# A change to a kernel

A Trainium2 kernel in raw Bass. Each change is traced through the code before it is run; then its result is given, and at the end why.

## The inputs

From the reference program:

~~~python
kernel_name = 'mk_gnn_ffn_d2_gnn_r8_d1d545'
~~~

The reference program's inputs, by name, type and shape:

~~~text
x: float32 [1024, 512]
src: int32 [17408]
dst: int32 [17408]
L0_gnn_Wq: float32 [512, 512]
L0_gnn_bq: float32 [512]
L0_gnn_Wk: float32 [512, 512]
L0_gnn_bk: float32 [512]
L0_gnn_Wv: float32 [512, 512]
L0_gnn_bv: float32 [512]
L0_ffn_gate_w: float32 [512, 8]
L0_ffn_gate_b: float32 [8]
L0_ffn_w1: float32 [8, 512, 256]
L0_ffn_b1: float32 [8, 256]
L0_ffn_w2: float32 [8, 256, 512]
L0_ffn_b2: float32 [8, 512]
L1_gnn_W1: float32 [512, 1024]
L1_gnn_b1: float32 [1024]
L1_gnn_W2: float32 [1024, 512]
L1_gnn_b2: float32 [512]
L1_gnn_eps: float32 [1]
L1_ffn_Wq: float32 [512, 512]
L1_ffn_bq: float32 [512]
L1_ffn_Wk: float32 [512, 512]
L1_ffn_bk: float32 [512]
L1_ffn_Wv: float32 [512, 512]
L1_ffn_bv: float32 [512]
L1_ffn_Wo: float32 [512, 512]
L1_ffn_bo: float32 [512]
L1_ffn_g1: float32 [512]
L1_ffn_beta1: float32 [512]
L1_ffn_g2: float32 [512]
L1_ffn_beta2: float32 [512]
L1_ffn_Wg: float32 [512, 8]
L1_ffn_bg: float32 [8]
L1_ffn_W1: float32 [8, 512, 256]
L1_ffn_b1: float32 [8, 256]
L1_ffn_W2: float32 [8, 256, 512]
L1_ffn_b2: float32 [8, 512]
~~~

## The kernel

This version passes the check below. Parts that the changes do not touch are left out, as marked.

~~~python
import concourse.bass as bass
from concourse import mybir
F32 = mybir.dt.float32
F32R = mybir.dt.float32r
F16 = mybir.dt.float16
I32 = mybir.dt.int32
U32 = mybir.dt.uint32
ALU = mybir.AluOpType
ACT = mybir.ActivationFunctionType
X_AXIS = mybir.AxisListType.X
Copy, Identity = ACT.Copy, ACT.Identity
P = 128
def ds(i, n=1):
    return bass.ds(i, n)
def build(nc, a, out, ctx):
# ... lines 16 to 20 left out
    NEXP, _, HID = a["L0_ffn_w1"].shape
# ... lines 22 to 43 left out
    ident = const("ident", [P, P], F32)
# ... lines 45 to 195 left out
    PS = nc.alloc_psum_tensor("PS", [P, 8, 512], F32)
# ... lines 197 to 214 left out
    def stage_semaphores(stage, names, **rings):
        one = {n: sem(f"{stage}_{n}") for n in names.split()}
        more = {n: [sem(f"{stage}_{n}{i}") for i in range(k)] for n, k in rings.items()}
# ... lines 218 to 253 left out
    def _(sp):
# ... lines 255 to 394 left out
    def _(gp):
# ... lines 396 to 399 left out
        gp.memset(ident[:, :], 0.0).then_inc(setup, 1)
# ... lines 401 to 414 left out
        gp.affine_select(out=ident[:, :], in_=ident[:, :], compare_op=ALU.not_equal, fill=1.0,
# ... lines 416 to 508 left out
    def _(act):
# ... lines 510 to 557 left out
        for t in range(NT):
            act.wait_ge(Q0["s_ps"], t + 1)
            copy(SR[:, t, :], banks((4, 0)[t % 2]), Q0["s_done"], scale=-D ** -0.5)
            for _ in range(min(2, QUADS - stepped[0])):
# ... lines 562 to 698 left out
        def q_hi(hp, half, bank=7):
# ... lines 700 to 704 left out
        def k_hi(hp, half, bank=7):
# ... lines 706 to 710 left out
        def v_copy(hp, half, bank=7):
            act.wait_ge(B["v_ps"], 2 * hp + half + 1)
            copy(VF[:, half, :], PS[:, bank, :], B["v_f"])
        def v_hi(hp, half, bank=7):
# ... lines 715 to 769 left out
    def _(v):
# ... lines 771 to 814 left out
        sort(v.tensor_tensor(in_tile[:, :, :], tile_f[:, :].unsqueeze(1).to_broadcast(per_tile),
                             blocks16[:, 0:NT].unsqueeze(2).to_broadcast(per_tile), ALU.is_equal))
# ... lines 817 to 841 left out
        sort(v.tensor_tensor(seen, seen, tile_base[:, :].unsqueeze(2).to_broadcast(per_tile), ALU.add))
# ... lines 843 to 852 left out
        def lanes():
# ... lines 854 to 857 left out
            for j in range(4):
                c = 4 * q + j
                got = v.scalar_tensor_tensor(out=edge_lanes[:, q % 2, j, :, :], in0=lanes1[:, :].unsqueeze(1).to_broadcast([P, 2, P]),
                                             scalar=edge_lane[:, c:c + 1], in1=edge_vals[:, c, :].unsqueeze(2).to_broadcast([P, 2, P]),
# ... lines 862 to 893 left out
        sort(v.tensor_tensor(tile_past[:, :, :], tile_end[:, :].unsqueeze(1).to_broadcast(per_block),
                             blocks16[:, 0:EDGE_BLOCKS].unsqueeze(2).to_broadcast(per_block), ALU.is_le))
# ... lines 896 to 898 left out
        v.tensor_tensor(X[:, :, :], X[:, :, :], row0[:, :].unsqueeze(1).to_broadcast([P, NT, D]), ALU.add).then_inc(Q0["bias"], 1)
# ... lines 900 to 955 left out
        def moe(turn, which, acc):
# ... lines 957 to 962 left out
            def weights_lo(n):
                for _ in range(n):
# ... lines 965 to 975 left out
            own(v.tensor_tensor(gtmp[:, :, :], lg[:, :, 1, :],
                            gbias[:, which, :].unsqueeze(1).to_broadcast([P, NT, NEXP]), ALU.add))
# ... lines 978 to 980 left out
            def wide(t):
                return t.unsqueeze(2).to_broadcast([P, NT, NEXP])
# ... lines 983 to 994 left out
            mine = gtmp[:, :, :].unsqueeze(3).to_broadcast(shape)
            other = gtmp[:, :, :].unsqueeze(2).to_broadcast(shape)
# ... lines 997 to 999 left out
            own(v.tensor_tensor(cmp4[:, 1], cmp4[:, 1], lower[:, :, :].unsqueeze(1).to_broadcast(shape), ALU.mult))
# ... lines 1001 to 1022 left out
            step(v.tensor_tensor(over[:, :, :], total.unsqueeze(2).to_broadcast([P, NEXP, NEXP]),
                                 edges128[:, 0:NEXP].unsqueeze(1).to_broadcast([P, NEXP, NEXP]), ALU.is_gt))
# ... lines 1025 to 1027 left out
            step(v.scalar_tensor_tensor(out=position[:, :, :], in0=block_start[:, :].unsqueeze(1).to_broadcast([P, NT, NEXP]),
# ... lines 1029 to 1036 left out
            step(v.tensor_tensor(reached[:, 0:KN, 0:nb + 1], places.unsqueeze(2).to_broadcast([P, KN, nb + 1]),
                                 edges128[:, 0:nb + 1].unsqueeze(1).to_broadcast([P, KN, nb + 1]), ALU.is_gt))
# ... lines 1039 to 1042 left out
            step(v.tensor_tensor(column_of[:, 0:KN, 0:nb], inside[:, 0:KN, 0:nb],
                                 token1[:, 0:K_, :].rearrange("p k t -> p (k t)").unsqueeze(2).to_broadcast([P, KN, nb]), ALU.mult))
            for c in range(K_):
                r = slice(c * NT, (c + 1) * NT)
                v.tensor_tensor(lane_of[:, r, :], lane[:, r].unsqueeze(2).to_broadcast([P, NT, P]),
                                lanes16[:, :].unsqueeze(1).to_broadcast([P, NT, P]), ALU.is_equal).then_inc(M["routed"], 1)
            step(v.scalar_tensor_tensor(out=past[:, 0:nb, :], in0=block_end[:, :].unsqueeze(1).to_broadcast([P, nb, NEXP]),
                                        scalar=float(P), in1=edges128[:, 0:nb].unsqueeze(2).to_broadcast([P, nb, NEXP]),
# ... lines 1051 to 1147 left out
        def diagonal(t):
            v.wait_ge(G["c_in"][t % 2], 16 * (t // 2) + 16)
            c = CG[:, t % 2, t * P:(t + 1) * P]
            v.scalar_tensor_tensor(out=c, in0=ident[:, :], scalar=eps1[:, 1:2], in1=c,
# ... lines 1152 to 1162 left out
        v.tensor_tensor(XN[:, :, :], XN[:, :, :], row0[:, :].unsqueeze(1).to_broadcast([P, NT, D]), ALU.add).then_inc(G["featsum"], 1)
# ... lines 1164 to 1185 left out
        v.tensor_tensor(XN[:, :, :], XN[:, :, :], row0[:, :].unsqueeze(1).to_broadcast([P, NT, D]), ALU.add).then_inc(B["bq"], 1)
        v.wait_ge(B["bq"], 4)
        def q_lo(hp, half, bank=7):
# ... lines 1189 to 1193 left out
        def k_lo(hp, half, bank=7):
# ... lines 1195 to 1199 left out
        def v_lo(hp, half, bank=7):
# ... lines 1201 to 1223 left out
        def output(hp, t, bank=7):
# ... lines 1225 to 1283 left out
    def _(pe):
        def transposes(turn, src, ready, before):
            for t in range(NT):
# ... lines 1287 to 1289 left out
                for k in range(KT):
                    got = pe.transpose(PS[:, t % 4, k * P:(k + 1) * P], src[:, t, k * P:(k + 1) * P], ident[:, :])
# ... lines 1292 to 1325 left out
                if k == KT - 1:
                    got.then_inc(Q0["ps"], 1)
                if i >= 2 and k % 2:
                    move_edges()
        pe.wait_ge(w_ready, 12)
        for par in range(2):
            pe.wait_ge(Q0["lo"][par], 4)
        for t in range(NT):
            if t >= 4:
                pe.wait_ge(Q0["v_done"], t - 3)
            q = slice(t * P, (t + 1) * P)
            for k in range(KT):
                got = three_pass(pe, [PS[:, t % 4, :]], XTH[:, k, q], XTL[:, k, q], [WH[:, 4 + k, :]], [WL[:, 4 + k, :]],
                                 k == 0, k == KT - 1)
                if k == KT - 1:
                    got.then_inc(Q0["v_ps"], 1)
                if k % 2:
                    move_edges()
        for t in range(NT):
            if t >= 2:
                pe.wait_ge(Q0["s_done"], t - 1)
            elif t == 1:
                pe.wait_ge(Q0["v_done"], NT - 2)
            q = slice(t * P, (t + 1) * P)
            for k in range(KT):
                got = three_pass(pe, two_banks((4, 0)[t % 2]), QH[:, k, q], QL[:, k, q], halves(KH, k), halves(KL, k),
                                 k == 0, k == KT - 1)
                if k == KT - 1:
                    got.then_inc(Q0["s_ps"], 1)
                if k % 2 and moved[0] < QUADS:
                    move_edges()
        tiles = [pe.alloc_register(f"tile{j}") for j in range(24)]
        pe.wait_ge(rows_ready, 1)
        pe.wait_ge(sort_dve, SORTS[1] + 5)
        pe.wait_ge(Q0["v_done"], NT)
        for r in range(2):
            for t in range(NT):
                if r:
                    pe.wait_ge((counted_act, counted_dve)[t % 2], t // 2 + 1)
                elif t == 0:
                    pe.wait_ge(Q0["s_done"], NT)
                pe.matmul(PS[:, t, :], count_rows[:, EDGE_BLOCKS - 1, :], columns16[:, 0:HALF], start=True, stop=True)
            for g in range(COUNT_GROUPS):
                if g % 6 == 0:
                    pe.load(tiles, block_tile[0:1, 4 * g:4 * g + 24])
                    held = [pe.snap(q, min_val=0, max_val=NT - 1) for q in tiles]
                pe.wait_ge(columns_ready, COUNT_GROUPS * r + g + 1)
                for j in range(4):
                    b = 4 * g + j
                    got = pe.matmul(PS[:, ds(held[b % 24]), :].rearrange("p a n -> p (a n)"), count_rows[:, b, :],
                                    count_columns[:, (COUNT_GROUPS * r + g) % 2, j, :], start=False, stop=False,
                                    skip_group_check=True)
                got.then_inc(columns_used, 1)
        for q in tiles:
            pe.free_register(q)
        def p_transposes(half, par):
            t = 2 * half + par
            pe.wait_ge(A["exp"], t + 1)
            if t >= 2:
                pe.wait_ge(A["t_lo"], t - 1)
            for k in range(NT):
                got = pe.transpose(banks(4 + 2 * par)[:, k * P:(k + 1) * P], PR[:, par, k * P:(k + 1) * P], ident[:, :])
            got.then_inc(A["t_ps"], 1)
        def values(half, par):
            t = 2 * half + par
            pe.wait_ge(A["t_lo"], t + 1)
            if t >= 2:
                pe.wait_ge(A["done"], t - 1)
            for k in range(NT):
                got = three_pass(pe, [PS[:, par, :]], PTH[:, par, k * P:(k + 1) * P], PTL[:, par, k * P:(k + 1) * P],
                                 [VH[:, k, :]], [VL[:, k, :]], k == 0, k == NT - 1)
            got.then_inc(A["av_ps"], 1)
        pe.wait_ge(counted_act, NT)
        pe.wait_ge(counted_dve, NT)
        p_transposes(0, 0)
        for i in range(NT // 2 - 1):
            p_transposes(i, 1)
            values(i, 0)
            p_transposes(i + 1, 0)
            values(i, 1)
# ... lines 1406 to 1412 stand in the diff
                pe.wait_ge(gw_ready, 1)
            for half in range(2):
                q = slice(half * HALF, (half + 1) * HALF)
                o = PS[0:2 * NEXP, 4 + half, :]
                for k in range(KT):
                    both, hi = gws[:, which, k, :], gws[:, which, k, 0:NEXP]
                    if k:
                        pe.matmul(o[0:NEXP, :], hi, LTL[:, k, q], start=False, stop=False)
                    got = pe.matmul(o, both, LTH[:, k, q], start=k == 0, stop=k == KT - 1)
                    if not k:
                        pe.matmul(o[0:NEXP, :], hi, LTL[:, k, q], start=False, stop=False)
                got.then_inc(M["lg_ps"], 1)
            for t in range(NT):
                pe.wait_ge(M["gt"], 3 * which + t // 4 + 1)
# ... lines 1427 to 1432 stand in the diff
                pe.matmul(PS[:, 2, 0:NT * NEXP], lhs[:, :], picked[:, (NT - 1 - j) * NEXP:(2 * NT - 1 - j) * NEXP],
                          start=j == 0, stop=j == NT - 1)
            for t in range(NT):
# ... lines 1436 to 1441 stand in the diff
                if i % NT == 0:
                    pe.wait_ge(M["routed"], routed(which, f"lanes{i // NT}"))
                got = pe.matmul(PS[:, 3, 0:nb], lane_of[:, i, :], column_of[:, i, 0:nb], start=i == 0, stop=i == K_ * NT - 1)
            got.then_inc(M["route_ps"], 1)
            pe.wait_ge(M["routed"], routed(which, "experts"))
            held = [pe.alloc_register(f"expert{which}_{b}") for b in range(nb)]
# ... lines 1448 to 1453 stand in the diff
                pe.wait_ge(M["rows_in"][g % 3], 16 * (g // 3) + 16)
                for k in range(KT):
                    got = pe.transpose(PS[:, g % 2, k * P:(k + 1) * P], BX[:, g % 3, k * P:(k + 1) * P], ident[:, :])
                got.then_inc(M["x_ps"], 1)
            def hidden(b):
                g = first + b
                if b == 0:
                    pe.wait_ge(M["w_lo"], sum(POOL_LO[:which + 1]))
                    pe.wait_ge(M["w_lo_dve"], lows + NEXP - POOL_LO[which])
                pe.wait_ge(M["x_lo"], g + 1)
                e = ds(experts[b])
                for k in range(KT):
                    w_hi_ = W1H[:, e, k, :].rearrange("p a n -> p (a n)")
                    w_lo_ = W1L[:, e, k, :].rearrange("p a n -> p (a n)")
                    got = three_pass(pe, [PS[:, 2 + g % 2, 0:HID]], BTH[:, g % 2, k, :], BTL[:, g % 2, k, :], [w_hi_], [w_lo_],
                                     k == 0, k == KT - 1)
                got.then_inc(M["h_ps"], 1)
            def hidden_transposed(b):
                g = first + b
                pe.wait_ge(M["gelu"], g + 1)
                for k in range(HB):
                    got = pe.transpose(PS[:, 4 + g % 2, k * P:(k + 1) * P], BH[:, g % 2, k * P:(k + 1) * P], ident[:, :])
                got.then_inc(M["t_ps"], 1)
            def out_rows(b):
                g = first + b
                if b == 0:
                    pe.wait_ge(M["w_lo_dve"], lows + 2 * NEXP - POOL_LO[which])
                pe.wait_ge(M["t_lo"], g + 1)
                if g >= 2:
                    pe.wait_ge(M["y_sb"], g - 1)
                e = ds(experts[b])
                for k in range(HB):
                    w_hi_ = W2H[:, e, k, :].rearrange("p a n -> p (a n)")
                    w_lo_ = W2L[:, e, k, :].rearrange("p a n -> p (a n)")
                    got = three_pass(pe, [PS[:, 6 + g % 2, :]], BHH[:, g % 2, k, :], BHL[:, g % 2, k, :], [w_hi_], [w_lo_],
                                     k == 0, k == HB - 1)
                got.then_inc(M["y_ps"], 1)
            rows_transposed(0)
            rows_transposed(1)
            hidden(0)
            for b in range(nb):
                hidden_transposed(b)
                if b + 2 < nb:
                    rows_transposed(b + 2)
                if b + 1 < nb:
                    hidden(b + 1)
                out_rows(b)
            pe.wait_ge(M["gates"], which + 1)
            for t in range(NT):
                got = pe.transpose(PS[0:NEXP, 4 + t // 4, (t % 4) * P:(t % 4 + 1) * P], gates[:, t, :], ident[:, :])
            got.then_inc(M["gt_ps"], 1)
            pe.wait_ge(M["gt"], 3 * which + 3)
            pe.wait_ge(M["y_sb"], first + nb)
            for t in range(NT):
                pe.matmul(PS[:, (4 + t) % 8, :], gatesT[0:NEXP, t * P:(t + 1) * P], b2[:, which, :],
                          start=True, stop=True).then_inc(M["g_ps"], 1)
        moe(1, 0, LN["xn"], NT)
        for t in range(NT):
            pe.wait_ge(G["lo"], t + 1)
            pe.wait_ge(G["clo"], t + 1)
            ch = [CGH[:, t % 2, h * HALF:(h + 1) * HALF] for h in range(2)]
            cl = [CGL[:, t % 2, h * HALF:(h + 1) * HALF] for h in range(2)]
            for k in range(KT):
                got = three_pass(pe, two_banks(2 * k), XNH[:, t, k * P:(k + 1) * P], XNL[:, t, k * P:(k + 1) * P],
                                 ch, cl, t == 0, t == NT - 1)
            got.then_inc(G["ps"], 1)
        pe.wait_ge(G["rt_lo"], KT)
        for g in range(2):
            for n in range(4):
                pe.wait_ge(w_ready, U_GNN + 8 * g + n + 1)
                if 4 * g + n >= 2:
                    pe.wait_ge(G["relu"], 4 * g + n - 1)
                columns(2 * (n % 2), n).then_inc(G["h_ps"], 1)
            pe.wait_ge(w_ready, U_GNN + 8 * g + 8)
            pe.wait_ge(G["ml"], 4 * g + 4)
            for t in range(NT):
                if NT * g + t >= 4:
                    pe.wait_ge(G["yfree"], NT * g + t - 3)
                for n in range(4):
                    got = three_pass(pe, [PS[:, 4 + t % 4, :]], MH[:, n, t * P:(t + 1) * P], ML[:, n, t * P:(t + 1) * P],
# ... lines 1534 to 1542 left out
        def project_k(hp, half, bank=7):
            pe.wait_ge(w_ready, U_ATT + 4 * hp + 1)
            project(0, half, bank).then_inc(B["k_ps"], 1)
        def project_q(hp, half, bank=7):
            pe.wait_ge(w_ready, U_ATT + 4 * hp + 2)
            project(1, half, bank).then_inc(B["q_ps"], 1)
        def project_v(hp, half, bank=7):
            pe.wait_ge(w_ready, U_ATT + 4 * hp + 3)
            project(2, half, bank).then_inc(B["v_ps"], 1)
        def transpose_v(hp, half, bank=7):
            pe.wait_ge(B["v_f"], 2 * hp + half + 1)
            for t in range(4):
                got = pe.transpose(PS[:, bank, t * P:(t + 1) * P], VF[:, half, t * P:(t + 1) * P], ident[:, :])
# ... lines 1556 to 1571 left out
        def head_transposes(i):
            pe.wait_ge(B["norm"], i + 1)
            for half in range(2):
                if i:
                    pe.wait_ge(B["t_lo"][half], i)
                for k in range(4):
                    c = 4 * half + k
                    got = pe.transpose(PS[:, 4 + half, k * P:(k + 1) * P], AP_[:, i % 4, c * P:(c + 1) * P], ident[:, :])
# ... lines 1580 to 1595 left out
        def output(hp, t, bank=7):
# ... lines 1597 to 1701 left out
~~~

## The check

Each version is built for the chip and then run in the instruction-level simulator with its race detector on. The run must end, and the outputs must be finite and agree with the reference within bounds. A version can fail by a data race, a semaphore race, a deadlock, NaN or inf, wrong values, a read of memory that it has not written, or a refusal by the build. The simulator fills memory that was never written with NaN and refuses most reads of bytes that still belong to an earlier tile. The race detector takes semaphore waits and drains, with what follows from them, as order. Queue order serves between TensorE's matmuls and transposes, except in the row-tile case below; on another engine it does not order a compute instruction's write after an earlier compute instruction's read, whatever the distance. It also counts as data races, when nothing orders them, two engines on one PSUM bank and 32-partition quadrant, reads included; two matmuls from different row tiles of one tiling mode into one bank and quadrant; and two Pool instructions in which different Q7 cores both read or both write the same 16 partitions, the cores being counted from each operand's start partition. A wait on an engine's compute instruction covers its earlier compute instructions. Most reads of SBUF or PSUM bytes last written under another tensor's name are refused, padding included.

## Change 1, to the kernel above

~~~diff
--- before.py
+++ after.py
@@ -1406,7 +1406,11 @@
         p_transposes(NT // 2 - 1, 1)
         values(NT // 2 - 1, 0)
         values(NT // 2 - 1, 1)
+        def keep_busy(n):
+            for _ in range(n):
+                pe.matmul(PS[:, 0, :], ident[:, :], ident[:, :].unsqueeze(1).to_broadcast([P, 4, P]), start=True, stop=True)
         def moe(turn, which, ready, before):
+            keep_busy(3)
             transposes(turn, XN, ready, before)
             pe.wait_ge(TR["done"], NT * (turn + 1))
             if which == 0:
@@ -1427,6 +1431,7 @@
                 got = pe.transpose(PS[:, 7, t * 2 * NEXP:(t + 1) * 2 * NEXP], gatesT[:, t * P:(t + 1) * P],
                                    ident[0:2 * NEXP, 0:2 * NEXP])
             got.then_inc(M["gt_ps"], 1)
+            keep_busy(4 if which == 0 else 2)
             pe.wait_ge(M["routed"], routed(which, "picked"))
             for j in range(NT):
                 lhs = ones16 if j else before16
@@ -1436,6 +1441,7 @@
                 got = pe.matmul(PS[:, 2, NT * NEXP:(NT + 1) * NEXP], ones16[:, :],
                                 picked[:, (NT - 1 + t) * NEXP:(NT + t) * NEXP], start=t == 0, stop=t == NT - 1)
             got.then_inc(M["route_ps"], 1)
+            keep_busy(6 if which == 0 else 4)
             K_, nb, first = CHOICES[which], BLOCKS[which], which * BLOCKS[0]
             lows = sum(2 * NEXP - n for n in POOL_LO[:which])
             for i in range(K_ * NT):
@@ -1448,6 +1454,7 @@
             for b in range(0, nb, 12):
                 pe.load(held[b:b + 12], expert_i[0:1, b:min(b + 12, nb)])
             experts = [pe.snap(r, min_val=0, max_val=NEXP - 1) for r in held]
+            keep_busy(4)
             pe.wait_ge(M["routed"], routed(which, "scatter"))
             def rows_transposed(b):
                 g = first + b
~~~

### Trace

1. The diff, hunk by hunk.
- Hunk 1: defines `keep_busy(n)`, n matmuls into `PS[:, 0, :]` (bank 0, 128 partitions, 512 fp32 columns), stationary `ident[:, :]`, moving `ident` broadcast to `[P, 4, P]`, `start=True, stop=True`, no semaphore. Calls `keep_busy(3)` at the top of `moe`, before `transposes`.
- Hunk 2: 4 or 2 such matmuls after `M["gt_ps"]`, before the wait on `routed(which, "picked")`.
- Hunk 3: 6 or 4 after the first `M["route_ps"]` increment.
- Hunk 4: 4 after the `experts` snaps, before the wait on `routed(which, "scatter")`.

2. Operand legality. The output is 4 × 128 = 512 fp32 = 2 KiB, one bank. `ident` is F32 in both roles, read from SBUF with dim 0 as partitions; the middle dim has step 0. The Trainium skill does not say how a step-0 moving operand fares in the build, so no refusal follows from the printed lines. `ident` is written under its own name by `gp.memset` and `gp.affine_select`, and PE already reads it in `p_transposes`. The values written are finite.

3. Hunk 1, first call `moe(1, 0, LN["xn"], NT)`. What precedes it on PE? The last lines are `values(NT // 2 - 1, 0)` and `values(NT // 2 - 1, 1)`. The 8 banks looped by `PS[:, t, :]` for `t in range(NT)` and the two groups `4 + t // 4` give NT = 8. So half = 3, and t = 6 (par 0) and t = 7 (par 1).

4. `values` accumulates into `PS[:, par, :]` and ends with `got.then_inc(A["av_ps"], 1)`. By hand:
- t = 0: bank 0, no `done` wait. t = 1: bank 1, none.
- t = 2: bank 0, waits `A["done"] >= 1`, the release of t = 0's result.
- t = 4: bank 0, waits `done >= 3`.
- t = 6: bank 0, waits `done >= 5`. t = 7: bank 1, waits `done >= 6`.
The pattern `t - 1` shows that `done >= n` releases the results of tiles 0 to n − 1. PE cannot read PSUM, so the reader is another engine; its lines are left out.

5. Is t = 6's result in bank 0 released before `keep_busy(3)` writes there? Releasing it takes `done >= 7`. The highest wait on PE is `done >= 6`, at t = 7. The other wait there, `A["t_lo"] >= 8`, concerns the copy out of banks 6 and 7 that feeds `PTH`/`PTL`. In the passing code the next bank-0 write is `pe.transpose(PS[:, t % 4, ...])` in `transposes`, behind that function's waits (lines 1287 to 1289, left out) with `ready = LN["xn"]`. `keep_busy(3)` stands above that call and carries no wait.

6. Could `t_lo >= 8` cover the read of t = 6 indirectly? PE issues `p_transposes(3, 1)`, then `values(3, 0)`, then `values(3, 1)`. Cover would need the engine raising `t_lo` to 8 to have first read bank 0 after `av_ps >= 7`, or to have waited for the engine that did. The reader's order is left out. Were that so in the steady loop, `t_lo >= t + 1` would imply `done >= t`, making the printed `done >= t - 1` wait redundant; no printed line gives such cover. The read of t = 6's result and the three new writes to bank 0 are left unordered.

7. Consequence. PE queue order puts the new matmuls after `values(3, 1)`, but orders nothing against another engine. The Trainium skill, page "PSUM — Partial Sum Buffer", states that two engines on one bank and quadrant at once collide, at any columns. The check counts this as a data race whatever the timing. If the write lands first, tile 6's attention output is also replaced by identity blocks.

8. Hunks 2 to 4. Each comes after `pe.wait_ge(TR["done"], NT * (turn + 1))`, 16 for turn 1, which releases the transposes' banks 0 to 3. The routing work in between uses banks 4, 5, 7, 2 and 3. In the first call the next bank-0 use is `rows_transposed(0)` for `g = first`, later in PE order, and its readers come behind `M["x_ps"]`. Those close on the `TR["done"]` line.

9. Written bits. `start=True` clears bits in bank 0 only. The groups in banks 2 and 3 are complete or start afresh, so no accumulation is disturbed.

10. Semaphores. No increments are added or moved, `got` is not rebound by `keep_busy`, and the extra matmuls wait on nothing: no semaphore race or deadlock arises.

11. The second `moe` call lies in lines 1597 to 1701, left out; it runs later than step 5 in any case.

12. Weighing. A build refusal over the step-0 operand has no printed support. The missing `done >= 7` before `keep_busy(3)` in the first `moe` call is an unordered write against a read of bank 0 on every schedule, and is met before wrong values are compared. The forecast is a data race on PSUM bank 0.

Verdict before the run: it fails with a data race (chance of passing: 17 in 100).

### Result

The version failed with a data race.

~~~text
PsumBankConflict: PSUM bank conflict (core 0): PE WRITE(PS) and the earlier DVE READ(PS) both use PSUM bank 0, partitions 0-31, and nothing orders them: the earlier instruction is DVE instruction #729 and engine PE is only synchronized with DVE instructions through #728.
Prior Instruction I-3868 : DVE TensorScalarPtr wait:S[att0_rden]>=7 out=[dt.float32@X_118_set+3072:[[4096, 128], [1, 512]]] in=[dt.float32@PS_set:[[4096, 128], [1, 512]], dt.float32@rden_114_set:[[4, 128], [1, 1]], dt.float32@X_118_set+3072:[[4096, 128], [1, 512]]] op0=AluOpType.mult reverse0=False op1=AluOpType.add reverse1=False apply_transpose=False is_tensor_scalar_addr=False is_scalar_tensor_tensor=True is_tensor_tensor_scan=False negate_second_output=False  update:S[att0_done]++1
Current Instruction I-10025 :  PE Matmult out=[dt.float32@PS_set:[[4096, 128], [1, 512]]] in=[dt.float32@ident_49_set:[[128, 128], [0, 4], [1, 128]], dt.float32@ident_49_set:[[128, 128], [1, 128]]] start_tensor_calc=True stop_tensor_calc=True tile_size=(128, 128) tile_position=(0, 0) 
~~~

## Trying a fix

Step 5 found this: DVE #729, which updates `att0_done` after `rden>=7`, reads tile 6's bank 0, while PE's waits reach only #728. `done >= 7` is missing. The second call's earlier bank-0 readers are not printed, so its three matmuls belong behind `TR["done"]`.

~~~diff
--- before.py
+++ after.py
@@ -1411,7 +1411,11 @@
                 pe.matmul(PS[:, 0, :], ident[:, :], ident[:, :].unsqueeze(1).to_broadcast([P, 4, P]), start=True, stop=True)
         def moe(turn, which, ready, before):
-            keep_busy(3)
+            if which == 0:
+                pe.wait_ge(A["done"], NT - 1)
+                keep_busy(3)
             transposes(turn, XN, ready, before)
             pe.wait_ge(TR["done"], NT * (turn + 1))
+            if which:
+                keep_busy(3)
             if which == 0:
                 pe.wait_ge(gw_ready, 1)
~~~

With NT = 8 the new wait is `done >= 7`, which counts #729; tile 7 lies in bank 1. The final increment to 8 likely follows in DVE order, so the wait is no semaphore race, and the increments need nothing from the new matmuls. The second call writes bank 0 after its transposes are released. The main remaining risk is an unprinted bank-0 reader that `TR["done"]` does not cover, at the later `keep_busy` calls too. Chance of passing: 88 in 100.

The patched version passed the check.

The pass confirms that `done >= 7` cures the first call's race; the patched version was not run on a chip. Moving the second call's three matmuls behind `TR["done"]` is a precaution resting on left-out lines: no run tested their old place. It gives up filling the wait before that call's transposes, and the first call's three now start only after tile 6's release.

## Why change 1 failed

The check, and the Trainium skill page "PSUM — Partial Sum Buffer", require an order between two engines on one bank and quadrant, and PE's queue does not give one. Before the change the next bank-0 write stood inside `transposes`, whose lines 1287 to 1289 are left out; waits there likely protected the read.

A chip is exposed too: overlap raises `PSUM_COLLISION`, and an early write replaces tile 6's result (not run).

The trace in hindsight. Step 5 decided it and holds. The message names the left-out reader of step 4 as DVE. It settles step 6, which rested on an inference about unprinted reader order: no wait of PE covers that read. It settles step 2's doubt for the build: the `[0, 4]` operand was accepted; on the chip not run. Step 8 rested on the unprinted meaning of `TR["done"]`; the patched version keeps the matmuls of hunks 2 to 4 in bank 0 and passes, which bears it out under the check. Step 11 rested on left-out lines: the failing run stopped at the first conflict, and the patched version moves the second call's three matmuls, so their old place stays untested.

To carry over. When filler matmuls are added to PE with a PSUM bank as scratch, find the other engines' last accesses to that bank in the quadrants written, and check that the waits already passed on PE cover them, directly or through another engine's waits. A loop's `t - 1` wait does not by itself cover the last two tiles when the loop ends.
